# A change to a kernel

A Trainium2 kernel in raw Bass. Each change is traced through the code before it is run; then its result is given, and at the end why.

## The inputs

The reference program's inputs, by name, type and shape:

~~~text
x: float32 [2, 1024, 256]
fside_Bx1x1024x16_0: float32 [2, 1, 256, 16]
cond_1024: float32 [2, 256]
L0_cond_W: float32 [256, 256]
L0_cond_fc_bias: float32 [256]
L0_ffn_router_weight: float32 [256, 16]
L0_ffn_gate_up_proj: float32 [16, 256, 256]
L0_ffn_gate_up_proj_bias: float32 [16, 256]
L0_ffn_down_proj: float32 [16, 128, 256]
L0_ffn_down_proj_bias: float32 [16, 256]
~~~

## The kernel

This version passes the check below. Parts that the changes do not touch are left out, as marked.

~~~python
import math
import concourse.bass as bass
from concourse import mybir
from contextlib import ExitStack
FP32 = mybir.dt.float32
FP32R = mybir.dt.float32r
BF16 = mybir.dt.bfloat16
U32 = mybir.dt.uint32
I32 = mybir.dt.int32
ALU = mybir.AluOpType
ACT = mybir.ActivationFunctionType
AX = mybir.AxisListType
ALPHA, LIMIT = 1.702, 7.0
GLU_MAX = LIMIT / (1.0 + math.exp(-ALPHA * LIMIT))
def adaln_moe_ffn(nc, x, fside, cond, cond_w, fc_bias, router_w, gate_up, gate_up_bias, down, down_bias, out):
    P = 128
    B, S, H = x.shape
    R = fside.shape[3]
    E, _, F2 = gate_up.shape
    INTER = F2 // 2
    TOPK = 2
    T = B * S
    NT = T // P
    HC = H // P
    GT = 4
    NG = NT // GT
    GPB = NG // B
    MAX_BLOCKS = T * TOPK // P + E - 1
    PAIRS_IN_BODY = 4
    RING = 2 * PAIRS_IN_BODY
    ITERS = -(-MAX_BLOCKS // RING)
    NB = ITERS * RING
    REGION = T + P
    XROWS = E * REGION + P
    WE = 2
    WARM_START, WARM_W, WARM_GAP, WARM_BIAS, WARM_SPREAD, WARM_EXPERTS = 11, 4, 10, 16, 2, 4
    PARTS = ("hi", "lo")
    SPLIT_AT = (0, WE, 3 * WE, 5 * WE, E)
    SPLIT_AFTER = [range(SPLIT_AT[g], SPLIT_AT[g + 1], WE) for g in range(NG)]
    RW = H + 1
    SKIP = T * TOPK
# ... lines 42 to 44 left out
    xs = nc.dram_tensor("dispatched", (XROWS, RW), FP32, kind="Internal").ap()
    rs = nc.dram_tensor("pair_results", (T * TOPK, H), FP32, kind="Internal").ap()
    rs_v = rs.rearrange("(k t p) h -> p k t h", p=P, k=TOPK)
    ctx = ExitStack()
    with ctx:
        def sb(name, shape, dt=FP32):
            return ctx.enter_context(nc.sbuf_tensor(name, shape, dt))
        def sem(name):
            return ctx.enter_context(nc.semaphore(name))
        x_sb = sb("x_sb", [P, NT, H])
        fs_nat = sb("fs_nat", [P, B, HC, R])
        fcb = sb("fcb", [P, HC])
# ... lines 57 to 74 left out
        ebase = sb("ebase", [P, E])
        iota_blk = sb("iota_blk", [E1, NB])
        iota_cnt = sb("iota_cnt", [E1, NT])
        ecol = sb("ecol", [E1, 4])
        pad = sb("pad", [P, RW])
        room = sb("room", [P, 3, 2 * 2 * INTER])
# ... lines 81 to 85 left out
        cbias = sb("cbias", [P, B, HC])
        yrow = sb("yrow", [P, NT, RW])
        lg = sb("lg", [P, NT, E])
        top = sb("top", [P, NT, 8])
        topi = sb("topi", [P, NT, 8], U32)
        mask = sb("mask", [P, GT, TOPK, E])
        multi = sb("multi", [P, GT, E1], BF16)
        gsum = sb("gsum", [P, NG, E1], BF16)
        rbase = sb("rbase", [P, GT, E])
        prod = sb("prod", [P, GT, TOPK, E])
        slot = sb("slot", [P, NT, TOPK], U32)
        ldif = sb("ldif", [P, NT])
        score = sb("score", [P, TOPK, NT])
        chosen = wT[:, :, :].rearrange("p c h -> p (c h)")[:, 0:NT * TOPK * E].rearrange(
            "p (t k e) -> p t k e", t=NT, k=TOPK)
        weff_room = weff[:, :, :, :].rearrange("p b c h -> p (b c h)")
        dense = weff_room[:, 0:NT * E].rearrange("p (t e) -> p t e", t=NT)
        dense3 = weff_room[:, NT * E:4 * NT * E].rearrange("p (t n e) -> p t n e", t=NT, n=3)
        cnt = sb("cnt", [E1, 1])
        over = sb("over", [E1, NT])
        nblk = sb("nblk", [E1, 1])
        cexc = sb("cexc", [E1, 1])
        cinc = sb("cinc", [E1, 1])
        base = sb("base", [E1, 1])
        started = sb("started", [E1, NB])
        owner = sb("owner", [E1, NB])
        rowat = sb("rowat", [E1, NB])
        rowown = sb("rowown", [E1, NB])
        table = sb("table", [1, 2, NB], I32)
        yg = sb("yg", [P, RING, RW])
        idx = sb("idx", [P, RING], U32)
        ygT = {part: sb(f"ygT_{part}", [P, 2, 2, HC, P], FP32R) for part in PARTS}
        glu, up1, act = (room[:, n, :].rearrange("p (b j f) -> p b j f", b=2, j=2) for n in range(3))
        gub = sb("gub", [P, 2, 2, F2])
        actT = {part: sb(f"actT_{part}", [P, 2, 2, P], FP32R) for part in PARTS}
        res = sb("res", [P, RING, H])
        xT = yg[:, :, :].rearrange("p a b -> p (a b)")[:, 0:2 * HC * GT * P].rearrange(
            "p (b c s) -> p b c s", b=2, c=HC)
        scoreT = [ygT[part][0:3 * E].rearrange("e a b c s -> e (a b c s)") for part in PARTS]
        yT = res[:, :, :].rearrange("p a b -> p (a b)").rearrange("p (b c s) -> p b c s", b=2, c=HC)
        def second(t):
            return yg[:, t, 0:H] if t < RING else res[:, t - RING, :]
        bank = [ctx.enter_context(nc.psum_tensor(f"bank{i}", [P, 512], FP32)) for i in range(8)]
        s_ident0 = sem("s_ident0")
        s_ident = sem("s_ident")
        s_const = sem("s_const")
        s_pad = sem("s_pad")
        s_dest = sem("s_dest")
        s_side_in = sem("s_side_in")
        s_w_in = sem("s_w_in")
        s_bias_in = sem("s_bias_in")
        s_router_in = sem("s_router_in")
        s_x = [sem(f"s_x{g}") for g in range(NG)]
        s_w = [sem(f"s_w{n}") for n in range(E // WE)]
        s_whi = sem("s_whi")
        s_wlo = sem("s_wlo")
        s_bsplit = sem("s_bsplit")
        s_db3 = sem("s_db3")
        s_ups = sem("s_ups")
        s_gub2 = sem("s_gub2")
        s_sel = sem("s_sel")
        s_gu_bias_ps = sem("s_gu_bias_ps")
        s_gu_bias = sem("s_gu_bias")
        s_gub = sem("s_gub")
        s_wT_ps = sem("s_wT_ps")
        s_wT = sem("s_wT")
        s_side_ps = sem("s_side_ps")
        s_eb = sem("s_eb")
        s_prefill = sem("s_prefill")
        s_fsT_ps = sem("s_fsT_ps")
        s_fsT = sem("s_fsT")
        s_weff = sem("s_weff")
        s_cbias = sem("s_cbias")
        s_xT_ps = sem("s_xT_ps")
        s_xT = sem("s_xT")
        s_xT_act = sem("s_xT_act")
        s_cond = sem("s_cond")
        s_yT = sem("s_yT")
        s_lg_ps = sem("s_lg_ps")
        s_lg = sem("s_lg")
        s_yn_ps = sem("s_yn_ps")
        s_yn = sem("s_yn")
        s_gsum = sem("s_gsum")
        s_multi = sem("s_multi")
        s_rank = sem("s_rank")
        s_slot = sem("s_slot")
        s_v = sem("s_v")
        s_first = [[sem(f"s_first{g}_{h}") for h in range(2)] for g in range(NG)]
        s_second = sem("s_second")
        s_cnt = sem("s_cnt")
        s_nblk = sem("s_nblk")
        s_pre = sem("s_pre")
        s_own = sem("s_own")
        s_tab_ps = sem("s_tab_ps")
        s_table = sem("s_table")
        s_yg = [sem(f"s_yg{u}") for u in range(PAIRS_IN_BODY)]
        s_ygT_ps = sem("s_ygT_ps")
        s_yhi = sem("s_yhi")
        s_ylo = sem("s_ylo")
        s_gu = sem("s_gu")
        s_glu = sem("s_glu")
        s_act = sem("s_act")
        s_actT_ps = sem("s_actT_ps")
        s_ahi = sem("s_ahi")
        s_alo = sem("s_alo")
        s_dn = sem("s_dn")
        s_res = sem("s_res")
        s_stored = [sem(f"s_stored{u}") for u in range(PAIRS_IN_BODY)]
        s_idx = sem("s_idx")
        s_up1 = sem("s_up1")
        s_back = [[sem(f"s_back{k}_{g}") for g in range(NG)] for k in range(TOPK)]
        s_score = sem("s_score")
        s_ldif = sem("s_ldif")
        s_dense = sem("s_dense")
        s_scoreT_ps = sem("s_scoreT_ps")
        s_scoreT = sem("s_scoreT")
        s_db_ps = sem("s_db_ps")
        s_db = sem("s_db")
        s_part = sem("s_part")
        s_sum = sem("s_sum")
        s_out = sem("s_out")
        xT_ps = [bank[c] for c in range(HC)]
        cond_ps = [bank[2 + c] for c in range(HC)]
# ... lines 209 to 218 left out
        def need(eng, semaphore, value):
            if not isinstance(value, int) or value > 0:
                eng.wait_ge(semaphore, value)
        def table_values(engine, row, start, n, top_value):
            return nc.values_load_multi_w_load_instructions(
                table[0:1, row, bass.ds(start, n)], engines=[engine], min_val=0, max_val=top_value,
                skip_runtime_bounds_check_because="the table's rows and experts come from counts that sum to "
                                                  "the number of pairs, whatever the inputs")[1]
        halves = [[range(t, t + GT // 2) for t in (g * GT, g * GT + GT // 2)] for g in range(NG)]
        def first_choices_placed(engine, g):
            for h in range(2):
                engine.wait_ge(s_first[g][h], 16 * GT // 2)
        def xT_copies(g, c):
            return g * HC + c + (1 if g == 0 and c == 0 else 0)
        def earlier(i, u, n):
            return (i, u - n) if u >= n else (i - 1, u - n + PAIRS_IN_BODY)
        @block.sync
        def _(sp):
            sp.dma_start(fs_nat[:, :, :, :], fside.rearrange("b a (c p) r -> p (b a) c r", p=P)).then_inc(s_side_in, 16)
            sp.dma_start(w_nat[:, :, :], cond_w.rearrange("(c p) i -> p c i", p=P)).then_inc(s_w_in, 16)
            def load_x(g):
                sp.dma_start(x_sb[:, g * GT:(g + 1) * GT, :], x_v[:, g * GT:(g + 1) * GT, :]).then_inc(s_x[g], 16)
            load_x(0)
            sp.dma_start(fcb[:, :], fc_bias.rearrange("(c p) -> p c", p=P),
                         allow_slow_non_contiguous=True).then_inc(s_bias_in, 16)
            for b in range(B):
                sp.dma_start(cnd[:, b, :], cond[b, :].rearrange("(c p) -> p c", p=P),
                             allow_slow_non_contiguous=True).then_inc(s_bias_in, 16)
            load_x(1)
            sp.dma_start(rw[:, :, :], router_w.rearrange("(c p) e -> p c e", p=P)).then_inc(s_router_in, 16)
            for g in range(2, NG):
                load_x(g)
            sp.dma_start(braw[:, 0, :], gate_up_bias).then_inc(s_eb, 16)
            sp.dma_start(braw[:, 1, :], down_bias).then_inc(s_eb, 16)
            def load_weights(e):
                gu, dn = slice(e * HC * F2, (e + WE) * HC * F2), slice(e * H, (e + WE) * H)
                sp.dma_start(wgu_raw[:, gu].rearrange("p (e c f) -> p (e c) f", c=HC, f=F2),
                             gate_up[e:e + WE, :, :].rearrange("e (c p) f -> p (e c) f", p=P)
                             ).then_inc(s_w[e // WE], 16)
                sp.dma_start(wd_raw[:, dn].rearrange("p (e h) -> p e h", h=H),
                             down[e:e + WE, :, :].rearrange("e p h -> p e h")).then_inc(s_w[e // WE], 16)
            def prefill(e, n):
                sp.dma_start(xs[e * REGION:(e + n) * REGION, :].rearrange("(e r) c -> r e c", r=REGION)[0:P, :, :],
                             pad[:, :].unsqueeze(1).broadcast_to([P, n, RW])).then_inc(s_prefill, 16)
            for e in range(0, 4 * WE, WE):
                load_weights(e)
            sp.wait_ge(s_pad, 2)
            prefill(0, E // 4)
            first_choices_placed(sp, 0)
            load_weights(4 * WE)
            prefill(E // 4, E // 4)
            sp.wait_ge(s_bsplit, 2)
            for n, part in enumerate(("hi", "lo", "hi")):
                sp.dma_start(db3[n * E:(n + 1) * E, :].bitcast(FP32),
                             bsplit[part][:, 1, :].bitcast(FP32)).then_inc(s_db3, 16)
            for n, part in enumerate(PARTS):
                sp.dma_start(gub2[n * E:(n + 1) * E, :].bitcast(FP32),
                             bsplit[part][:, 0, :].bitcast(FP32)).then_inc(s_gub2, 16)
            first_choices_placed(sp, 1)
            for e in range(5 * WE, 7 * WE, WE):
                load_weights(e)
            first_choices_placed(sp, 2)
            load_weights(7 * WE)
            prefill(E // 2, E // 4)
            first_choices_placed(sp, 3)
            prefill(3 * E // 4, E // 4)
            sp.dma_start(xs[E * REGION:XROWS, :], pad[:, :]).then_inc(s_prefill, 16)
            def load_blocks(i, rows=None):
                rows = rows or table_values(mybir.EngineType.SP, 0, i * RING, RING, XROWS - P)
                for r in range(RING):
                    if r % 2 == 0:
                        need(sp, s_idx, (i - 1) * PAIRS_IN_BODY + r // 2 + 1)
                    sp.dma_start(yg[:, r, :], xs[bass.ds(rows[r], P), :]).then_inc(s_yg[r // 2], 16)
            sp.wait_ge(s_table, 1)
            rows = table_values(mybir.EngineType.SP, 0, 0, RING, XROWS - P)
            sp.wait_ge(s_prefill, 16 * 5)
            sp.wait_ge(s_second, 16 * NT)
            load_blocks(0, rows)
            with sp.Fori(1, ITERS) as i:
                load_blocks(i)
            for u in range(PAIRS_IN_BODY):
                sp.wait_ge(s_stored[u], 32 * ITERS)
            for g in range(NG):
                ts = slice(g * GT, (g + 1) * GT)
                sp.dma_start(yrow[:, ts, 0:H], rs_v[:, 0, ts, :]).then_inc(s_back[0][g], 16)
                half, h0 = (yg[:, :, 0:H], g * GT) if g < NG // 2 else (res, g * GT - RING)
                sp.dma_start(half[:, h0:h0 + GT, :], rs_v[:, 1, ts, :]).then_inc(s_back[1][g], 16)
        @block.gpsimd
        def _(pool):
            nc.gpsimd.memset(ident[:, :], 0.0).then_inc(s_ident0, 1)
            pool.wait_ge(s_ident0, 1)
            nc.gpsimd.affine_select(out=ident[:, :], in_=ident[:, :], compare_op=ALU.not_equal, fill=1.0,
                                    base=0, pattern=[[-1, P]], channel_multiplier=1).then_inc(s_ident, 1)
            nc.gpsimd.memset(pad[:, 0:H], 0.0).then_inc(s_pad, 1)
            nc.gpsimd.iota(pad[:, H:RW].bitcast(I32), pattern=[[0, 1]], base=SKIP,
                           channel_multiplier=0).then_inc(s_pad, 1)
            nc.gpsimd.memset(tri[:, :], 1.0).then_inc(s_const, 1)
            nc.gpsimd.memset(trif[:, :], 1.0).then_inc(s_const, 1)
            nc.gpsimd.memset(ones_b[:, :], 1.0).then_inc(s_const, 1)
            nc.gpsimd.memset(ones_f[:, :], 1.0).then_inc(s_const, 1)
            nc.gpsimd.memset(ecol[:, :], 0.0).then_inc(s_const, 1)
            nc.gpsimd.iota(iota_e[:, :], pattern=[[1, E]], base=0, channel_multiplier=0,
                           allow_small_or_imprecise_dtypes=True).then_inc(s_const, 1)
            nc.gpsimd.iota(ebase[:, :], pattern=[[REGION, E]], base=P, channel_multiplier=0,
                           allow_small_or_imprecise_dtypes=True).then_inc(s_const, 1)
            nc.gpsimd.iota(iota_blk[:, :], pattern=[[1, NB]], base=0, channel_multiplier=0,
                           allow_small_or_imprecise_dtypes=True).then_inc(s_const, 1)
            nc.gpsimd.iota(iota_cnt[:, :], pattern=[[P, NT]], base=0, channel_multiplier=0,
                           allow_small_or_imprecise_dtypes=True).then_inc(s_const, 1)
            pool.wait_ge(s_const, 9)
            nc.gpsimd.affine_select(out=tri[:, :], in_=tri[:, :], compare_op=ALU.is_gt, fill=0.0,
                                    base=0, pattern=[[1, P]], channel_multiplier=-1).then_inc(s_const, 1)
            nc.gpsimd.affine_select(out=trif[:, :], in_=trif[:, :], compare_op=ALU.is_gt, fill=0.0,
                                    base=0, pattern=[[1, E1]], channel_multiplier=-1).then_inc(s_const, 1)
            nc.gpsimd.iota(ecol[:, 0:1], pattern=[[0, 1]], base=0, channel_multiplier=REGION,
                           allow_small_or_imprecise_dtypes=True).then_inc(s_const, 1)
            nc.gpsimd.affine_select(out=ecol[:, 1:2], in_=ecol[:, 1:2], compare_op=ALU.is_ge, fill=float(P),
                                    base=-E, pattern=[[0, 1]], channel_multiplier=1).then_inc(s_const, 1)
            nc.gpsimd.iota(ecol[:, 2:3], pattern=[[0, 1]], base=0, channel_multiplier=1,
                           allow_small_or_imprecise_dtypes=True).then_inc(s_const, 1)
            nc.gpsimd.affine_select(out=ecol[:, 3:4], in_=ecol[:, 3:4], compare_op=ALU.is_gt, fill=float(NB),
                                    base=E, pattern=[[0, 1]], channel_multiplier=-1).then_inc(s_const, 1)
            pool.wait_ge(s_const, 15)
            nc.gpsimd.affine_select(out=ecol[:, 2:3], in_=ecol[:, 2:3], compare_op=ALU.is_gt, fill=0.0,
                                    base=E, pattern=[[0, 1]], channel_multiplier=-1).then_inc(s_const, 1)
            nc.gpsimd.iota(yrow[:, :, H].bitcast(I32), pattern=[[P, NT]], base=0,
                           channel_multiplier=1).then_inc(s_dest, 1)
            def scatter(ts, k, done):
                for t in ts:
                    nc.gpsimd.indirect_dma_start(
                        out=xs, out_offset=bass.IndirectOffsetOnAxis(ap=slot[:, t, k:k + 1], axis=0),
                        in_=yrow[:, t, :], in_offset=None).then_inc(done, 16)
            pool.wait_ge(s_dest, 1)
            for g in range(NG):
# ... lines 353 to 356 left out
                for h in range(2):
                    pool.wait_ge(s_first[g][h], 16 * GT // 2)
                    dest = yrow[:, halves[g][h].start:halves[g][h].stop, H].bitcast(I32)
                    nc.gpsimd.tensor_scalar(dest, dest, float(T), None, ALU.add).then_inc(s_dest, 1)
                    pool.wait_ge(s_dest, 2 * g + h + 2)
                    scatter(halves[g][h], 1, s_second)
# ... lines 363 to 365 left out
            def store_blocks():
                for s in range(RING):
                    if s % 2 == 0:
                        pool.reg_add(pairs_wanted, pairs_wanted, 1)
                    pool.wait_ge(s_dest, 2 * NG + 1)
                    pool.wait_ge(s_res, pairs_wanted)
                    nc.gpsimd.indirect_dma_start(
                        out=rs, out_offset=bass.IndirectOffsetOnAxis(ap=idx[:, s:s + 1], axis=0),
                        in_=res[:, s, :], in_offset=None,
                        bounds_check=last_row, oob_is_err=False).then_inc(s_stored[s // 2], 16)
            with pool.Fori(0, ITERS):
                store_blocks()
        @block.scalar
        def _(act_e):
# ... lines 380 to 389 left out
            for g in range(NG):
# ... lines 391 to 396 left out
                for h in range(2):
                    act_e.wait_ge(s_yn_ps, 2 * g + h + 1)
                    t = g * GT + 2 * h
                    nc.scalar.activation(yrow[:, t:t + 2, 0:H], yn_ps[h], ACT.Copy).then_inc(s_yn, 1)
                if g == NG - 1:
                    act_e.wait_ge(s_ldif, 1)
                    nc.scalar.activation(score[:, 0, :], ldif[:, :], ACT.Sigmoid).then_inc(s_score, 1)
                    nc.scalar.activation(score[:, 1, :], ldif[:, :], ACT.Sigmoid, scale=-1.0).then_inc(s_score, 1)
                for e in SPLIT_AFTER[g]:
                    act_e.wait_ge(s_w[e // WE], 32)
# ... lines 407 to 418 left out
            def y_hi(p, u):
                act_e.wait_ge(s_ygT_ps, p + 1)
                need(act_e, s_gu, p - 1)
                nc.scalar.activation(ygT["hi"][:, u % 2], ygT_ps[u % 2], ACT.Copy).then_inc(s_yhi, 1)
            def act_hi(p, u):
                act_e.wait_ge(s_actT_ps, p + 1)
                need(act_e, s_dn, p - 1)
                nc.scalar.activation(actT["hi"][:, u % 2], actT_ps[u % 2], ACT.Copy).then_inc(s_ahi, 1)
            def gelu_sigmoid(p, u):
                act_e.wait_ge(s_gub, p + 1)
                need(act_e, s_act, p - 1)
                nc.scalar.activation(glu[:, u % 2], gub[:, u % 2, :, 0:F2:2],
                                     ACT.Gelu_apprx_sigmoid).then_inc(s_glu, 1)
            def copy_res(i, u):
                act_e.wait_ge(s_dn, i * PAIRS_IN_BODY + u + 1)
                nc.scalar.activation(res[:, 2 * u:2 * u + 2, :], dn_ps[u % 2], ACT.Copy).then_inc(s_res, 1)
            def copy_index(i, u):
                need(act_e, s_stored[u], 32 * i)
                nc.scalar.copy(idx[:, 2 * u:2 * u + 2], yg[:, 2 * u:2 * u + 2, H].bitcast(U32)).then_inc(s_idx, 1)
            def experts(i, first=False, last=False):
                for u in range(PAIRS_IN_BODY):
                    p = i * PAIRS_IN_BODY + u
                    if not (last and u == PAIRS_IN_BODY - 1):
                        y_hi(p + 1, u + 1)
                    if not (first and u == 0):
                        copy_index(*earlier(i, u, 1))
                    if not (first and u <= 2):
                        copy_res(*earlier(i, u, 3))
                    if not (first and u == 0):
                        act_hi(p - 1, u - 1)
                    gelu_sigmoid(p, u)
# ... lines 450 to 459 left out
            for t in range(0, NT, 2):
                act_e.wait_ge(s_sum, t + 2)
                act_e.dma_start(out_v[:, t:t + 2, :], x_sb[:, t:t + 2, :]).then_inc(s_out, 16)
            act_e.wait_ge(s_out, 16 * NT // 2)
        @block.tensor
        def _(pe):
            def warm_up(n, spare):
                for _ in range(n):
                    nc.tensor.transpose(spare[:, 0:P], ident[:, :], ident[:, :])
# ... lines 469 to 482 left out
            def side_product(b):
                pe.wait_ge(s_fsT, 2)
                for ic in range(HC):
                    last = nc.tensor.matmul(bank[6 + b][:, ic * H:(ic + 1) * H], fsTs[:, b, ic * P:(ic + 1) * P],
                                            fsT[:, b, :], start=True, stop=True)
                last.then_inc(s_side_ps, 1)
            def transpose_x(g):
                pe.wait_ge(s_x[g], 16)
                for c in range(HC):
                    if g == 1 and c == 1:
                        pe.wait_ge(s_xT_act, 1)
                    elif g >= 1:
                        pe.wait_ge(s_xT, xT_copies(g - 1, c))
                    for q in range(GT):
                        last = nc.tensor.transpose(xT_ps[c][:, q * P:(q + 1) * P],
                                                   x_sb[:, g * GT + q, c * P:(c + 1) * P], ident[:, :])
                    last.then_inc(s_xT_ps, 1)
            def cond_product(g):
                pe.wait_ge(s_xT, xT_copies(g, HC - 1))
                if g == 0:
                    pe.wait_ge(s_xT_act, 1)
                for oc in range(HC):
                    if g >= 1:
                        pe.wait_ge(s_yT, (g - 1) * HC + oc + 1)
                    for ic in range(HC):
                        last = nc.tensor.matmul(cond_ps[oc][:, :], weff[:, g // GPB, ic, oc * P:(oc + 1) * P],
                                                xT[:, g % 2, ic, :], start=(ic == 0), stop=(ic == HC - 1))
                    last.then_inc(s_cond, 1)
            def logits(g):
                pe.wait_ge(s_yT, (g + 1) * HC)
                if g >= 1:
                    pe.wait_ge(s_lg, g)
                for q in range(GT):
                    for c in range(HC):
                        last = nc.tensor.matmul(lg_ps[:, q, :], yT[:, g % 2, c, q * P:(q + 1) * P], rw[:, c, :],
                                                start=(c == 0), stop=(c == HC - 1))
                last.then_inc(s_lg_ps, 1)
            def y_by_token(g):
                for h in range(2):
                    if g >= 1:
                        pe.wait_ge(s_yn, 2 * (g - 1) + h + 1)
                    for j in range(2):
                        q = 2 * h + j
                        for c in range(HC):
                            last = nc.tensor.transpose(yn_ps[h][:, j, c * P:(c + 1) * P],
                                                       yT[:, g % 2, c, q * P:(q + 1) * P], ident[:, :])
                    last.then_inc(s_yn_ps, 1)
            def ranks(g):
                pe.wait_ge(s_gsum, g + 1)
                if g >= 1:
                    pe.wait_ge(s_slot, g)
                nc.tensor.matmul(rank_ps, tri[:, :], multi[:, :, 0:E], start=True, stop=False)
                for q in range(GT - 1):
                    n = GT - 1 - q
                    last = nc.tensor.matmul(rank_ps[:, q + 1:GT, :], ones_b[:, :],
                                            multi[:, q:q + 1, 0:E].broadcast_to([P, n, E]),
                                            start=False, stop=(g == 0 and q == GT - 2))
                for j in range(g):
                    last = nc.tensor.matmul(rank_ps, ones_b[:, :], gsum[:, j:j + 1, 0:E].broadcast_to([P, GT, E]),
                                            start=False, stop=(j == g - 1))
                last.then_inc(s_rank, 1)
# ... lines 544 to 551 left out
            pe.wait_ge(s_weff, B)
            pe.wait_ge(s_const, 16)
            for g in range(NG):
                logits(g)
                y_by_token(g)
                if g < NG - 1:
                    warm_up(WARM_GAP, bank[3])
                ranks(g)
                if g + 1 < NG:
                    cond_product(g + 1)
                if g + 2 < NG:
                    transpose_x(g + 2)
            pe.wait_ge(s_slot, NG)
            for g in range(NG):
                last = nc.tensor.matmul(bank[5][0:E1, 128:129], gsum[:, g, :], ones_b[:, 0:1],
                                        start=(g == 0), stop=(g == NG - 1))
            last.then_inc(s_cnt, 1)
            pe.wait_ge(s_nblk, 1)
            nc.tensor.matmul(bank[5][0:E1, 136:137], trif[:, :], nblk[:, :], start=True, stop=True).then_inc(s_pre, 1)
            pe.wait_ge(s_dense, 1)
            for t in range(NT):
                last = nc.tensor.transpose(scoreT_ps[t // GT][:, (t % GT) * P:(t % GT + 1) * P], dense3[:, t, :, :],
                                           ident[:, :])
                if t % GT == GT - 1:
                    last.then_inc(s_scoreT_ps, 1)
            pe.wait_ge(s_own, 1)
            nc.tensor.matmul(bank[5][0:1, 144:144 + NB], ones_f[:, 0:1], rowown[:, :], start=True, stop=True)
            nc.tensor.matmul(bank[5][0:1, 208:208 + NB], ecol[:, 2:3], owner[:, :],
                             start=True, stop=True).then_inc(s_tab_ps, 1)
            warm_up(WARM_BIAS, bank[4])
            pe.wait_ge(s_db3, 48)
            pe.wait_ge(s_yn, 2 * NG)
            pe.wait_ge(s_scoreT, NG)
            def spread_biases(n):
                if n >= 2:
                    pe.wait_ge(s_gu_bias, n - 1)
                    warm_up(WARM_SPREAD, bank[4 + n % 2])
                for j in range(2):
                    e = 2 * n + j
                    last = nc.tensor.matmul(bank[4 + n % 2][:, j * F2:(j + 1) * F2],
                                            sel[:, e:e + 1].broadcast_to([2 * E, P]), gub2[:, :],
                                            start=True, stop=True)
                last.then_inc(s_gu_bias_ps, 1)
            pe.wait_ge(s_gub2, 32)
            pe.wait_ge(s_sel, 1)
            pe.wait_ge(s_table, 1)
            for k in range(NT // 2):
                for n in range(k * E // NT, (k + 1) * E // NT):
                    spread_biases(n)
                if k >= 6:
                    pe.wait_ge(s_db, k - 5)
                for t in range(2 * k, 2 * k + 2):
                    last = nc.tensor.matmul(db_ps[k][:, t % 2, :],
                                            scoreT[t // RING][:, t % RING * P:(t % RING + 1) * P], db3[:, :],
                                            start=True, stop=True)
                last.then_inc(s_db_ps, 1)
            owners = table_values(mybir.EngineType.PE, 1, 0, RING, E - 1)
            pe.wait_ge(s_wlo, E // WE)
            pe.wait_ge(s_db, NT // 2 - 2)
            TERMS = (("hi", "hi"), ("hi", "lo"), ("lo", "hi"))
            def transpose_y(i, u):
                pe.wait_ge(s_yg[u], 32 * i + 32)
                for j in range(2):
                    for c in range(HC):
                        last = nc.tensor.transpose(ygT_ps[u % 2][:, j, c, :], yg[:, 2 * u + j, c * P:(c + 1) * P],
                                                   ident[:, :])
                last.then_inc(s_ygT_ps, 1)
            def gate_up_product(i, u, owners):
                pe.wait_ge(s_ylo, i * PAIRS_IN_BODY + u + 1)
                for j in range(2):
                    e = owners[j]
                    o = gu_ps[u % 2][:, j, :]
                    for c in range(HC):
                        for n, (yp, wp) in enumerate(TERMS):
                            last = nc.tensor.matmul(o, ygT[yp][:, u % 2, j, c, :],
                                                    wgu[wp][:, bass.ds(e * (HC * F2) + c * F2, F2)],
                                                    start=(c == 0 and n == 0),
                                                    stop=(c == HC - 1 and n == len(TERMS) - 1))
                last.then_inc(s_gu, 1)
            def transpose_act(i, u):
                pe.wait_ge(s_act, i * PAIRS_IN_BODY + u + 1)
                for j in range(2):
                    last = nc.tensor.transpose(actT_ps[u % 2][:, j, :], act[:, u % 2, j, :], ident[:, :])
                last.then_inc(s_actT_ps, 1)
            def down_product(i, u, owners):
                p = i * PAIRS_IN_BODY + u
                pe.wait_ge(s_alo, p + 1)
                need(pe, s_res, p - 1)
                for j in range(2):
                    e = owners[j]
                    o = dn_ps[u % 2][:, j, :]
                    for n, (ap, wp) in enumerate(TERMS):
                        last = nc.tensor.matmul(o, actT[ap][:, u % 2, j, :], wd[wp][:, bass.ds(e * H, H)],
                                                start=(n == 0), stop=(n == len(TERMS) - 1))
                last.then_inc(s_dn, 1)
            def experts(i, owners=None, first=False, last=False):
                end = PAIRS_IN_BODY - 1
                back = 0 if first else 4
                owners = owners or table_values(mybir.EngineType.PE, 1, i * RING - back, RING + back, E - 1)
                for u in range(PAIRS_IN_BODY):
                    if u < end:
                        transpose_y(i, u + 1)
                    elif not last:
                        transpose_y(i + 1, 0)
                    at = back + 2 * u
                    gate_up_product(i, u, owners[at:at + 2])
                    if not (first and u == 0):
                        transpose_act(*earlier(i, u, 1))
                    if first and u == 2:
                        pe.wait_ge(s_db, NT // 2)
                    if not (first and u <= 1):
                        down_product(*earlier(i, u, 2), owners[at - 4:at - 2])
# ... lines 664 to 674 left out
        def _(dve):
            own_steps = [0]
            def after(ins):
                own_steps[0] += 1
                ins.then_inc(s_v, 1)
                dve.wait_ge(s_v, own_steps[0])
            dve.wait_ge(s_fsT, 1)
            nc.vector.tensor_scalar(fsTs[:, :, :], fsT[:, :, :], 1.0 / (H * R), None, ALU.mult).then_inc(s_fsT, 1)
            def add_side(b):
                dve.wait_ge(s_side_ps, b + 1)
                dve.wait_ge(s_wT, 1)
                nc.vector.tensor_tensor(weff[:, b, :, :], bank[6 + b][:, :].rearrange("p (c h) -> p c h", c=HC),
                                        wT[:, :, :], ALU.add).then_inc(s_weff, 1)
            def split_biases():
                dve.wait_ge(s_eb, 32)
                ups = braw[:, 0, 1:F2:2]
                nc.vector.tensor_scalar(ups, ups, 1.0, None, ALU.add).then_inc(s_ups, 1)
                dve.wait_ge(s_ups, 1)
                nc.vector.tensor_copy(bsplit["hi"][:, :, :], braw[:, :, :]).then_inc(s_bsplit, 1)
                dve.wait_ge(s_bsplit, 1)
                nc.vector.tensor_tensor(bsplit["lo"][:, :, :], braw[:, :, :], bsplit["hi"][:, :, :].bitcast(FP32),
                                        ALU.subtract).then_inc(s_bsplit, 1)
                nc.vector.tensor_tensor(sel[:, :], ident[0:2 * E, 0:E], ident[0:2 * E, E:2 * E],
                                        ALU.add).then_inc(s_sel, 1)
            def split_weights(experts):
                for e in experts:
                    dve.wait_ge(s_whi, 2 * (e // WE + 1))
                    gu, dn = slice(e * HC * F2, (e + WE) * HC * F2), slice(e * H, (e + WE) * H)
                    nc.vector.tensor_tensor(wgu["lo"][:, gu], wgu_raw[:, gu], wgu["hi"][:, gu].bitcast(FP32),
                                            ALU.subtract)
                    nc.vector.tensor_tensor(wd["lo"][:, dn], wd_raw[:, dn], wd["hi"][:, dn].bitcast(FP32),
                                            ALU.subtract).then_inc(s_wlo, 1)
            def copy_xT(g):
                for c in range(HC if g else 1):
                    dve.wait_ge(s_xT_ps, g * HC + c + 1)
                    if g >= 2:
                        dve.wait_ge(s_cond, (g - 1) * HC)
                    nc.vector.tensor_copy(xT[:, g % 2, c, :], xT_ps[c][:, :]).then_inc(s_xT, 1)
            def choose(g):
                ts = slice(g * GT, (g + 1) * GT)
                dve.wait_ge(s_lg_ps, g + 1)
                nc.vector.tensor_copy(lg[:, ts, :], lg_ps).then_inc(s_lg, 1)
                dve.wait_ge(s_lg, g + 1)
                for t in range(g * GT, (g + 1) * GT):
# ... lines 719 to 729 left out
                with nc.allow_low_precision("counts up to 8 are exact"):
                    nc.vector.tensor_reduce(gsum[:, g, :], multi[:, :, :].rearrange("p t e -> p e t"),
                                            axis=AX.X, op=ALU.add).then_inc(s_gsum, 1)
            def place(g):
                ts = slice(g * GT, (g + 1) * GT)
                dve.wait_ge(s_rank, g + 1)
                after(nc.vector.tensor_tensor(rbase[:, :, :], rank_ps,
                                              ebase[:, :].unsqueeze(1).broadcast_to([P, GT, E]), ALU.add))
                after(nc.vector.tensor_tensor(prod[:, :, :, :], mask[:, :, :, :],
                                              rbase[:, :, :].unsqueeze(2).broadcast_to([P, GT, TOPK, E]), ALU.mult))
                with nc.allow_low_precision("row numbers are integers below 2^24"):
                    nc.vector.tensor_reduce(slot[:, ts, :], prod[:, :, :, :], axis=AX.X, op=ALU.add).then_inc(s_slot, 1)
            add_side(0)
            copy_xT(0)
            dve.wait_ge(s_bias_in, 16 * (1 + B))
            for b in range(B):
                last = nc.vector.tensor_tensor(cbias[:, b, :], cnd[:, b, :], fcb[:, :], ALU.add)
            last.then_inc(s_cbias, 1)
            add_side(1)
# ... lines 749 to 762 left out
            dve.wait_ge(s_cnt, 1)
            after(nc.vector.tensor_copy(cnt[:, :], bank[5][0:E1, 128:129]))
            after(nc.vector.tensor_scalar(over[:, :], iota_cnt[:, :], cnt[:, 0:1], None, ALU.is_lt))
            after(nc.vector.tensor_reduce(nblk[:, :], over[:, :], axis=AX.X, op=ALU.add))
            nc.vector.tensor_tensor(nblk[:, :], nblk[:, :], ecol[:, 3:4], ALU.add).then_inc(s_nblk, 1)
            every = [P, NT, TOPK, E]
            after(nc.vector.tensor_tensor(chosen[:, :, :, :], topi[:, :, 0:TOPK].unsqueeze(3).broadcast_to(every),
                                          iota_e[:, :].unsqueeze(1).unsqueeze(1).broadcast_to(every), ALU.is_equal))
            dve.wait_ge(s_score, 2)
            after(nc.vector.tensor_tensor(chosen[:, :, :, :], chosen[:, :, :, :],
                                          score[:, :, :].rearrange("p k t -> p t k").unsqueeze(3).broadcast_to(every),
                                          ALU.mult))
            after(nc.vector.tensor_tensor(dense[:, :, :], chosen[:, :, 0, :], chosen[:, :, 1, :], ALU.add))
            nc.vector.tensor_copy(dense3[:, :, 0, :].bitcast(FP32R), dense[:, :, :])
            after(nc.vector.tensor_copy(dense3[:, :, 1, :].bitcast(FP32R), dense[:, :, :]))
            nc.vector.tensor_tensor(dense3[:, :, 2, :], dense[:, :, :], dense3[:, :, 0, :],
                                    ALU.subtract).then_inc(s_dense, 1)
            late = SPLIT_AFTER[NG - 1]
            split_weights(late[0:1])
            dve.wait_ge(s_pre, 1)
            after(nc.vector.tensor_copy(cexc[:, :], bank[5][0:E1, 136:137]))
            after(nc.vector.tensor_tensor(cinc[:, :], cexc[:, :], nblk[:, :], ALU.add))
            after(nc.vector.tensor_tensor(base[:, :], cexc[:, :], ecol[:, 1:2], ALU.mult))
            after(nc.vector.tensor_tensor(base[:, :], base[:, :], cnt[:, :], ALU.add))
            after(nc.vector.tensor_tensor(base[:, :], base[:, :], ecol[:, 0:1], ALU.add))
            after(nc.vector.tensor_scalar(started[:, :], iota_blk[:, :], cexc[:, 0:1], None, ALU.is_ge))
            after(nc.vector.scalar_tensor_tensor(owner[:, :], iota_blk[:, :], cinc[:, 0:1], started[:, :],
                                                 ALU.is_lt, ALU.mult))
            after(nc.vector.tensor_scalar(rowat[:, :], iota_blk[:, :], ecol[:, 1:2], base[:, 0:1],
                                          ALU.mult, ALU.subtract))
            nc.vector.scalar_tensor_tensor(rowown[:, :], rowat[:, :], -1.0, owner[:, :],
                                           ALU.mult, ALU.mult).then_inc(s_own, 1)
            split_weights(late[1:2])
            dve.wait_ge(s_tab_ps, 1)
            after(nc.vector.tensor_copy(table[0:1, 0, :], bank[5][0:1, 144:144 + NB]))
            nc.vector.tensor_copy(table[0:1, 1, :], bank[5][0:1, 208:208 + NB]).then_inc(s_table, 1)
            split_weights(late[2:])
            for k in range(NT // 2):
                dve.wait_ge(s_db_ps, k + 1)
                xk = x_sb[:, 2 * k:2 * k + 2, :]
                nc.vector.tensor_tensor(xk, xk, db_ps[k], ALU.add).then_inc(s_db, 1)
            def y_lo(p, u):
                dve.wait_ge(s_yhi, p + 1)
                nc.vector.tensor_tensor(ygT["lo"][:, u % 2], ygT_ps[u % 2], ygT["hi"][:, u % 2].bitcast(FP32),
                                        ALU.subtract).then_inc(s_ylo, 1)
            def act_lo(p, u):
                dve.wait_ge(s_ahi, p + 1)
                nc.vector.tensor_tensor(actT["lo"][:, u % 2], actT_ps[u % 2], actT["hi"][:, u % 2].bitcast(FP32),
                                        ALU.subtract).then_inc(s_alo, 1)
            def add_bias(p, u, owners):
                dve.wait_ge(s_gu, p + 1)
                for j in range(2):
                    last = nc.vector.tensor_tensor(gub[:, u % 2, j, :], gu_ps[u % 2][:, j, :],
                                                   gu_bias[:, bass.ds(owners[j] * F2, F2)], ALU.add)
                last.then_inc(s_gub, 1)
            def activate(p, u):
                b = u % 2
                dve.wait_ge(s_gub, p + 1)
                nc.vector.tensor_scalar(up1[:, b], gub[:, b, :, 1:F2:2], 1.0 - LIMIT, 1.0 + LIMIT,
                                        ALU.max, ALU.min).then_inc(s_up1, 1)
                dve.wait_ge(s_up1, p + 1)
                dve.wait_ge(s_glu, p + 1)
                need(dve, s_actT_ps, p - 1)
                nc.vector.scalar_tensor_tensor(act[:, b], glu[:, b], GLU_MAX, up1[:, b],
                                               ALU.min, ALU.mult).then_inc(s_act, 1)
            def experts(i, first=False, last=False):
                owners = table_values(mybir.EngineType.DVE, 1, i * RING, RING, E - 1)
                for u in range(PAIRS_IN_BODY):
                    p = i * PAIRS_IN_BODY + u
                    if not (last and u == PAIRS_IN_BODY - 1):
                        y_lo(p + 1, u + 1)
                    add_bias(p, u, owners[2 * u:2 * u + 2])
                    if not (first and u == 0):
                        act_lo(p - 1, u - 1)
                    activate(p, u)
            y_lo(0, 0)
            dve.wait_ge(s_gu_bias, E // 2)
            experts(0, first=True)
            with dve.Fori(1, ITERS - 1) as i:
                experts(i)
            experts(ITERS - 1, last=True)
            act_lo(ITERS * PAIRS_IN_BODY - 1, PAIRS_IN_BODY - 1)
            for g in range(NG):
                for k in range(TOPK):
                    dve.wait_ge(s_back[k][g], 16)
                    for t in range(g * GT, (g + 1) * GT):
                        r = second(t) if k else yrow[:, t, 0:H]
                        last = nc.vector.scalar_tensor_tensor(x_sb[:, t, :], r, score[:, k, t:t + 1],
                                                              x_sb[:, t, :], ALU.mult, ALU.add)
                        if k == TOPK - 1:
                            last.then_inc(s_sum, 1)
                    if k == 0:
                        last.then_inc(s_part, 1)
                        dve.wait_ge(s_part, g + 1)
_INS = ["x", "fside_Bx1x1024x16_0", "cond_1024", "L0_cond_W", "L0_cond_fc_bias", "L0_ffn_router_weight",
        "L0_ffn_gate_up_proj", "L0_ffn_gate_up_proj_bias", "L0_ffn_down_proj", "L0_ffn_down_proj_bias"]
def kernel(**inputs):
    import numpy as np
    import concourse.bacc as bacc
    from concourse.bass_utils import run_bass_kernel_spmd
    nc = bacc.Bacc("TRN2", target_bir_lowering=False, num_devices=1)
    arrays, args = {}, []
    for name in _INS:
        a = np.ascontiguousarray(inputs[name])
        arrays[f"in_{name}"] = a
        args.append(nc.dram_tensor(f"in_{name}", a.shape, mybir.dt.from_np(a.dtype), kind="ExternalInput").ap())
    shape = inputs["x"].shape
    out = nc.dram_tensor("out", shape, FP32, kind="ExternalOutput").ap()
    adaln_moe_ffn(nc, *args, out)
    r = run_bass_kernel_spmd(nc, [arrays], core_ids=[0])
    return r.results[0]["out"]
~~~

## The check

Each version is built for the chip and then run in the instruction-level simulator with its race detector on. The run must end, and the outputs must be finite and agree with the reference within bounds. A version can fail by a data race, a semaphore race, a deadlock, NaN or inf, wrong values, a read of memory that it has not written, or a refusal by the build. The simulator fills memory that was never written with NaN and refuses most reads of bytes that still belong to an earlier tile.

## Change 1, to the kernel above

~~~diff
--- before.py
+++ after.py
@@ -112,6 +112,8 @@
         rowat = sb("rowat", [E1, NB])
         rowown = sb("rowown", [E1, NB])
         table = sb("table", [1, 2, NB], I32)
+        filled = sb("filled", [1, PAIRS_IN_BODY])
+        landed = sb("landed", [1, PAIRS_IN_BODY], I32)
         yg = sb("yg", [P, RING, RW])
         idx = sb("idx", [P, RING], U32)
         ygT = {part: sb(f"ygT_{part}", [P, 2, 2, HC, P], FP32R) for part in PARTS}
@@ -123,8 +125,6 @@
             "p (b c s) -> p b c s", b=2, c=HC)
         scoreT = [ygT[part][0:3 * E].rearrange("e a b c s -> e (a b c s)") for part in PARTS]
         yT = res[:, :, :].rearrange("p a b -> p (a b)").rearrange("p (b c s) -> p b c s", b=2, c=HC)
-        def second(t):
-            return yg[:, t, 0:H] if t < RING else res[:, t - RING, :]
         bank = [ctx.enter_context(nc.psum_tensor(f"bank{i}", [P, 512], FP32)) for i in range(8)]
         s_ident0 = sem("s_ident0")
         s_ident = sem("s_ident")
@@ -178,6 +178,7 @@
         s_own = sem("s_own")
         s_tab_ps = sem("s_tab_ps")
         s_table = sem("s_table")
+        s_landed = sem("s_landed")
         s_yg = [sem(f"s_yg{u}") for u in range(PAIRS_IN_BODY)]
         s_ygT_ps = sem("s_ygT_ps")
         s_yhi = sem("s_yhi")
@@ -296,13 +297,18 @@
             load_blocks(0, rows)
             with sp.Fori(1, ITERS) as i:
                 load_blocks(i)
+            sp.wait_ge(s_landed, 1)
+            for u in range(PAIRS_IN_BODY):
+                wanted = sp.value_load(landed[0:1, u:u + 1], min_val=32, max_val=32 * ITERS)
+                sp.wait_ge(s_stored[u], wanted)
+            for k in range(TOPK):
+                for g in range(NG):
+                    if k == 1:
+                        sp.wait_ge(s_part, g + 1)
+                    ts = slice(g * GT, (g + 1) * GT)
+                    sp.dma_start(yrow[:, ts, 0:H], rs_v[:, k, ts, :]).then_inc(s_back[k][g], 16)
             for u in range(PAIRS_IN_BODY):
                 sp.wait_ge(s_stored[u], 32 * ITERS)
-            for g in range(NG):
-                ts = slice(g * GT, (g + 1) * GT)
-                sp.dma_start(yrow[:, ts, 0:H], rs_v[:, 0, ts, :]).then_inc(s_back[0][g], 16)
-                half, h0 = (yg[:, :, 0:H], g * GT) if g < NG // 2 else (res, g * GT - RING)
-                sp.dma_start(half[:, h0:h0 + GT, :], rs_v[:, 1, ts, :]).then_inc(s_back[1][g], 16)
         @block.gpsimd
         def _(pool):
             nc.gpsimd.memset(ident[:, :], 0.0).then_inc(s_ident0, 1)
@@ -576,7 +582,8 @@
                     last.then_inc(s_scoreT_ps, 1)
             pe.wait_ge(s_own, 1)
             nc.tensor.matmul(bank[5][0:1, 144:144 + NB], ones_f[:, 0:1], rowown[:, :], start=True, stop=True)
-            nc.tensor.matmul(bank[5][0:1, 208:208 + NB], ecol[:, 2:3], owner[:, :],
+            nc.tensor.matmul(bank[5][0:1, 208:208 + NB], ecol[:, 2:3], owner[:, :], start=True, stop=True)
+            nc.tensor.matmul(bank[5][0:1, 272:272 + NB], ecol[:, 1:2], owner[:, :],
                              start=True, stop=True).then_inc(s_tab_ps, 1)
             warm_up(WARM_BIAS, bank[4])
             pe.wait_ge(s_db3, 48)
@@ -796,6 +803,10 @@
             dve.wait_ge(s_tab_ps, 1)
             after(nc.vector.tensor_copy(table[0:1, 0, :], bank[5][0:1, 144:144 + NB]))
             nc.vector.tensor_copy(table[0:1, 1, :], bank[5][0:1, 208:208 + NB]).then_inc(s_table, 1)
+            after(nc.vector.tensor_reduce(
+                filled[:, :], bank[5][0:1, 272:272 + NB].rearrange("p (i u s) -> p u i s", i=ITERS, s=2)[:, :, :, 0],
+                axis=AX.X, op=ALU.add))
+            nc.vector.tensor_scalar(landed[:, :], filled[:, :], 32.0 / P, None, ALU.mult).then_inc(s_landed, 1)
             split_weights(late[2:])
             for k in range(NT // 2):
                 dve.wait_ge(s_db_ps, k + 1)
@@ -842,18 +853,18 @@
                 experts(i)
             experts(ITERS - 1, last=True)
             act_lo(ITERS * PAIRS_IN_BODY - 1, PAIRS_IN_BODY - 1)
-            for g in range(NG):
-                for k in range(TOPK):
+            for k in range(TOPK):
+                for g in range(NG):
                     dve.wait_ge(s_back[k][g], 16)
+                    if k == 1:
+                        dve.wait_ge(s_part, g + 1)
                     for t in range(g * GT, (g + 1) * GT):
-                        r = second(t) if k else yrow[:, t, 0:H]
-                        last = nc.vector.scalar_tensor_tensor(x_sb[:, t, :], r, score[:, k, t:t + 1],
+                        last = nc.vector.scalar_tensor_tensor(x_sb[:, t, :], yrow[:, t, 0:H], score[:, k, t:t + 1],
                                                               x_sb[:, t, :], ALU.mult, ALU.add)
-                        if k == TOPK - 1:
+                        if k == 1:
                             last.then_inc(s_sum, 1)
                     if k == 0:
                         last.then_inc(s_part, 1)
-                        dve.wait_ge(s_part, g + 1)
 _INS = ["x", "fside_Bx1x1024x16_0", "cond_1024", "L0_cond_W", "L0_cond_fc_bias", "L0_ffn_router_weight",
         "L0_ffn_gate_up_proj", "L0_ffn_gate_up_proj_bias", "L0_ffn_down_proj", "L0_ffn_down_proj_bias"]
 def kernel(**inputs):
~~~

### Trace

1. Hunks in order.
   - `filled` ([1,4] FP32) and `landed` ([1,4] I32) are new SBUF buffers.
   - `second(t)` is removed.
   - Semaphore `s_landed` is new.
   - SP tail: waits on `s_landed`, loads four register values and waits on `s_stored[u]` with them. It then reads `rs` into `yrow` for k=0, and for k=1 after `s_part`. The full `s_stored` waits move to the end.
   - PE: a third small matmul into `bank[5][0:1, 272:272 + NB]`, which now carries the `s_tab_ps` increment.
   - DVE, after the `s_table` increment: a reduce from that bank 5 range into `filled`, then a scale into `landed` with `s_landed`.
   - DVE tail: loops swapped to k outer and g inner, reading `yrow` for both k.

2. Sizes. `load_weights(7 * WE)` with WE = 2 and `range(SPLIT_AT[g], ...)` over four groups fit E = 16, NG = 4, NT = 16, T = 2048. HC must be at least 2, because `copy_xT(0)` leaves c=1 to ACT. `bank[6 + b][:, ic * H:(ic + 1) * H]` needs HC*H at most 512, so HC = 2 and H = 256. `braw` holds a gate_up bias row and a down bias row in one shape, so F2 = 256. MAX_BLOCKS = 32 + 15 = 47, RING = 8, ITERS = 6, NB = 48. The three table ranges in bank 5 are 144..191, 208..255 and 272..319: disjoint and inside 512 columns. SBUF growth is a few bytes.

3. Is the new matmul's value right? `ecol[:, 1:2]` is filled with P for rows below E and stays 0 for row E. `owner` is one-hot per block, so the product is 128 for a real block and 0 for an idle one. Operands `ecol` and `owner` are ready by `s_own` and the earlier `s_const` 16 wait. A `start=True` matmul clears written-bits for the bank but not data, so columns 144..255 survive for the two table copies. The product itself closes.

4. Is the `filled` view legal? `"p (i u s) -> p u i s"` with i=6, s=2 gives u=4, and index 0 on s leaves [1,4,6]. Summing the innermost axis gives [1,4] FP32. One PSUM input on VectorE is allowed. Scaling by 32/128 gives 32 per occupied iteration. Real blocks number at least 32, so every u gets at least 128 and at most 192, inside `min_val=32, max_val=32 * ITERS`. `after(...)` orders `filled` before the scale.

5. Who may overwrite bank 5 while that reduce reads it? On DVE the order is: `dve.wait_ge(s_tab_ps, 1)`, copy of row 0, copy of row 1 `.then_inc(s_table, 1)`, then the new `tensor_reduce` from `bank[5][0:1, 272:320]`. The `s_table` increment therefore fires when the second copy completes, before the reduce has completed and with no tie to it.

6. PE side. After the table matmuls come `warm_up(WARM_BIAS, bank[4])`, waits on `s_db3`, `s_yn`, `s_scoreT`, `s_gub2`, `s_sel`, then `pe.wait_ge(s_table, 1)`. That last wait was the one that released bank 5 from its DVE readers.
   - k=0: `spread_biases(0)` writes `bank[4]`, then two products go into `db_ps[0]`.
   - k=1: `spread_biases(1)` has n=1, so `if n >= 2` skips the `s_gu_bias` wait. It writes `bank[4 + 1]` columns 0..255 (j=0) and 256..511 (j=1) on all 128 partitions. The j=1 write covers columns 272..319 of partition 0.

7. Does any other wait order the reduce before k=1? `s_db` is waited in this loop only `if k >= 6`, and its DVE increments come after the reduce, too late for k=1. `s_db3`, `s_gub2` and `s_sel` come from bias splitting. `s_yn` is ACT's, and `s_scoreT` is not raised by any printed line after the reduce; its increments are in left-out lines, but PE already waited it before `s_table`. `s_landed` is waited only by SP. So the matmul write and the VectorE read of the same PSUM bytes are unordered. The Trainium skill's PSUM page says TensorE writing and VectorE reading one bank and quadrant at the same time raises a collision, and asks for a semaphore guard per bank and quadrant. Even the j=0 write, at other columns, falls in that bank and quadrant. This is a finding.

8. Correct timing would usually let the short reduce run before k=1, so values might well survive. The detector, however, asks about ordering by semaphores, and none exists. The PE does not even wait for a DVE instruction later than the `s_table` one.

9. Remaining: can `s_stored[u]` reach `wanted` from later stores? `copy_index(i, u)` waits `s_stored[u]` at `32 * i` before writing `idx`. `copy_res(i, u)` follows it in ACT's queue, and the store waits on `s_res`. Iteration i's stores therefore start only once the earlier 32*i have landed. For u=0 with 32 blocks, wanted is 128, met by iterations 0..3 only. No borrowed increments.

10. Do later idle stores touch `rs` during the reads? Idle blocks load pad rows, whose last column is `SKIP` = 4096, and the store has `bounds_check=last_row, oob_is_err=False`. `last_row` is set in left-out lines; with SKIP past the last row of `rs`, the intended effect is no write.

11. Is `yrow` safe? Its scatter readers completed before `load_blocks(0)`, for the second choices by `s_second` at 16*NT and for the first choices by Pool's `s_first` waits ahead of them. For k=1, SP waits `s_part` at g+1, raised by the last k=0 accumulate of group g. DVE also waits `s_part` before re-reading `x_sb`. `s_back[k][g]` guards each load. These close.

12. The removed per-group pairing leaves ACT's output waits `s_sum` at t+2, still raised per t in rising order under k=1. The closing full `s_stored` waits are met by all six iterations, so no hang appears.

13. Weighing: the single fault is the DVE reduce from bank 5 placed after the `s_table` increment that frees bank 5 to `spread_biases(1)`. It is unordered on every schedule and is met before the SP tail. Forecast: the race detector reports a data race on bank 5.

Verdict before the run: it fails with a data race (chance of passing: 6 in 100).

### Result

The version failed with a data race.

~~~text
PsumBankConflict: PSUM bank conflict (core 0): PE WRITE(bank5) and the earlier DVE READ(bank5) both use PSUM bank 5, partitions 0-31, and nothing orders them: the earlier instruction is DVE instruction #114 and engine PE is only synchronized with DVE instructions through #113.
Prior Instruction I-2405 : DVE TensorReduce out=[dt.float32@filled_set:[[4, 1], [1, 4]]] in=[dt.float32@bank5_set+272:[[512, 1], [2, 4], [8, 6]]] op=AluOpType.add axis=AxisListType.X  update:S[s_v]++1
Current Instruction I-1100 :  PE Matmult out=[dt.float32@bank5_set:[[512, 128], [1, 256]]] in=[dt.float32r@gub2_set:[[256, 32], [1, 256]], dt.float32r@sel_set+2:[[16, 32], [0, 128]]] start_tensor_calc=True stop_tensor_calc=True tile_size=(32, 128) tile_position=(0, 0) 
~~~

## Why change 1 failed

Another version passed the same check. Against the failing version:

~~~diff
--- before.py
+++ after.py
@@ -298,9 +298,10 @@
             with sp.Fori(1, ITERS) as i:
                 load_blocks(i)
             sp.wait_ge(s_landed, 1)
+            wanted = [sp.value_load(landed[0:1, u:u + 1], min_val=32, max_val=32 * ITERS)
+                      for u in range(PAIRS_IN_BODY)]
             for u in range(PAIRS_IN_BODY):
-                wanted = sp.value_load(landed[0:1, u:u + 1], min_val=32, max_val=32 * ITERS)
-                sp.wait_ge(s_stored[u], wanted)
+                sp.wait_ge(s_stored[u], wanted[u])
             for k in range(TOPK):
                 for g in range(NG):
                     if k == 1:
@@ -801,11 +802,11 @@
                                            ALU.mult, ALU.mult).then_inc(s_own, 1)
             split_weights(late[1:2])
             dve.wait_ge(s_tab_ps, 1)
+            nc.vector.tensor_reduce(
+                filled[:, :], bank[5][0:1, 272:272 + NB].rearrange("p (i u s) -> p u i s", i=ITERS, s=2)[:, :, :, 0],
+                axis=AX.X, op=ALU.add)
             after(nc.vector.tensor_copy(table[0:1, 0, :], bank[5][0:1, 144:144 + NB]))
             nc.vector.tensor_copy(table[0:1, 1, :], bank[5][0:1, 208:208 + NB]).then_inc(s_table, 1)
-            after(nc.vector.tensor_reduce(
-                filled[:, :], bank[5][0:1, 272:272 + NB].rearrange("p (i u s) -> p u i s", i=ITERS, s=2)[:, :, :, 0],
-                axis=AX.X, op=ALU.add))
             nc.vector.tensor_scalar(landed[:, :], filled[:, :], 32.0 / P, None, ALU.mult).then_inc(s_landed, 1)
             split_weights(late[2:])
             for k in range(NT // 2):
~~~

The new matmul puts P for each real block and 0 for each idle one in `bank[5][0:1, 272:272 + NB]`. VectorE reads them with the added `tensor_reduce`, queued after the copy that carries `.then_inc(s_table, 1)`.

TensorE passes `pe.wait_ge(s_table, 1)`. At k=1 it runs `spread_biases(1)`, where `if n >= 2` skips the `s_gu_bias` wait, and writes `bank[4 + n % 2]`, which is bank 5. The message shows this ordering limit: the reduce is DVE #114, PE is synchronized through #113, and the reduce increments only `s_v`. The write named starts at column 0 with `sel_set+2`, so e=2, j=0. It does not touch columns 272 to 319, but bank and partitions 0-31 coincide, and that is what the check counts.

The passing kernel has the same `spread_biases` writes. There the `s_table` copy was the last bank 5 read before them, so the wait covered every reader.

Hunk 2 queues the reduce before both table copies, so `s_table` follows it in VectorE's in-order queue. That cures the missing order. Hunk 1 only moves SP's register loads ahead of its `s_stored` waits and touches neither bank 5 nor `s_table`. The copy's `after(...)` wait stands between the reduce and the scaling that reads `filled`.

The rule is the PSUM page's: guard by bank and quadrant. It states that a simultaneous TensorE write and VectorE read corrupts data and raises an error, so a run on a chip could return wrong data if the two overlap; no such run is shown here.

The trace in hindsight. The forecast was right. Steps 5 to 7 decided it: `s_table` fires before the reduce, and no other printed wait ties PE to it. Step 7 also foresaw the pair that the message prints, "Even the j=0 write, at other columns, falls in that bank and quadrant".

Step 10 rested on the left-out `last_row`, and step 7's remark on `s_scoreT` partly on left-out lines. The passing version keeps the count matmul, the four `s_stored` waits and the swapped loops, so in the simulator, for its input, steps 3, 4 and 9 to 12 raise no failure. That says nothing about the chip.

To carry over. When a change adds a read of a PSUM bank that later matmuls reuse, check that the semaphore which releases the bank is raised by that read, by a later compute instruction or drain of its engine, or behind a wait for one of these. Compare whole bank and quadrant, not columns.
